# A change to a kernel

A Trainium2 kernel in raw Bass. Each change is traced through the code before it is run; then its result is given, and at the end why.

## The inputs

From the reference program:

~~~python
kernel_name = 'mk_flamingo_gated_d1_seqx_r4_c9df8a'
~~~

The reference program's inputs, by name, type and shape:

~~~text
x: float32 [16, 128, 1024]
ctx_4096: float32 [16, 128, 1024]
g_xattn: float32 [1]
g_ffn: float32 [1]
L0_xattn_Wq: float32 [1024, 1024]
L0_xattn_bq: float32 [1024]
L0_xattn_Wk: float32 [1024, 1024]
L0_xattn_bk: float32 [1024]
L0_xattn_Wv: float32 [1024, 1024]
L0_xattn_bv: float32 [1024]
L0_xattn_interference: float32 [16, 4, 4]
L0_xattn_amp: float32 [1]
L0_xattn_Wo: float32 [1024, 1024]
L0_xattn_bo: float32 [1024]
L0_ffn_W_org: float32 [1024, 1024]
L0_ffn_lora_down: float32 [8, 1024, 64]
L0_ffn_lora_up: float32 [8, 64, 1024]
L0_ffn_lora_keys: float32 [8, 128]
L0_ffn_Wq: float32 [128, 1024]
~~~

## The kernel

This version passes the check below. Parts that the changes do not touch are left out, as marked.

~~~python
from contextlib import ExitStack
import concourse.bass as bass
from concourse import mybir
F32 = mybir.dt.float32
F32R = mybir.dt.float32r
ALU = mybir.AluOpType
ACT = mybir.ActivationFunctionType
AX = mybir.AxisListType
P = 128
EPS = 1e-5
class Job:
    def __init__(self, pe, dve, act=None, reads=0, pe_wait=None, act_wait=None, dve_wait=None,
                 act_pre=None, dve_pre=None):
        self.pe, self.dve, self.act, self.reads = pe, dve, act, reads
        self.pe_wait, self.act_wait, self.dve_wait = pe_wait, act_wait, dve_wait
        self.act_pre, self.dve_pre = act_pre, dve_pre
class Line:
    def __init__(self, banks, filled, scaled, emptied):
        self.banks, self.jobs = banks, []
        self.filled, self.scaled, self.emptied = filled, scaled, emptied
    def add(self, job):
        self.jobs.append(job)
        return len(self.jobs)
# ... lines 24 to 29 left out
    def run_tensor(self, pe):
        ring = len(self.banks)
# ... lines 32 to 62 left out
def build(nc, x, ctx_cols, g_xattn, g_ffn, wq, wk, wv, biases, interference, amp, wo_rows, bo,
          w_org_rows, down_rows, lora_up, keys_cols, w_key, out):
    NB, S, D = x.shape
    _, NH, NM = interference.shape
    DK = D // (NH * NM)
    HM = NH * NM
    NE, R, _ = lora_up.shape
    NK = w_key.shape[0]
    T = NB * S
    KC = D // P
    GB = 4
    NG = NB // GB
    GT = GB * S
    HALF = 512
    LC = NE * R // P
    STACK = 3 * DK
# ... lines 79 to 81 left out
    NOCT = HM // OCT
# ... lines 83 to 90 left out
    top = ExitStack()
    with top:
        def sem(name):
            return top.enter_context(nc.semaphore(name))
        def sb(name, shape, dt=F32, stack=top):
            return stack.enter_context(nc.sbuf_tensor(name, shape, dt))
        def arriving(name, rows, before=0):
            with ExitStack() as overlaid:
                if before:
                    sb(f"{name}_before", [P, before], stack=overlaid)
                tile = sb(name, [P, rows, D], stack=overlaid)
            return [tile[:, j, :] for j in range(rows)]
        banks = [top.enter_context(nc.psum_tensor(f"bank{i}", [P, HALF], F32)) for i in range(8)]
# ... lines 104 to 109 stand in the diff
        def link(ins):
            chain[0] += 1
            ins.then_inc(s_chain, 1)
            nc.vector.wait_ge(s_chain, chain[0])
# ... lines 114 to 117 left out
        def three_products(bank_ap, station, moving, chunks):
            last = None
            for i, k in enumerate(chunks):
# ... lines 121 to 123 left out
                last = nc.tensor.matmul(bank_ap, sl, mh, start=False, stop=(i == len(chunks) - 1))
# ... lines 125 to 138 left out
        with ExitStack() as overlaid:
            yin, raw_d = ([sb(f"{n}{i}", [P, D], F32, overlaid)[:] for i in range(2)] for n in ("yin", "raw_d"))
        early_q = {i: sb(f"early_q{i}", [ROWS, 2, 4, P], F32R) for i in (2, 3, 1)}
        early_k = {i: sb(f"early_k{i}", [ROWS, 4, P], F32R) for i in (2, 3)}
        KQ, EARLY = 6, 4
# ... lines 144 to 157 left out
        NRAW = 3
# ... lines 159 to 161 left out
        with ExitStack() as st, nc.Block() as block:
# ... lines 163 to 182 left out
            @block.gpsimd
# ... lines 184 to 188 left out
            @block.scalar
            def _(act):
                act.wait_ge(s_gate, 2 * 16)
                act.activation(gates[:], graw[:], ACT.Tanh).then_inc(s_g, 1)
# ... lines 193 to 198 stand in the diff
                dve.wait_ge(s_in, 2 * 16)
                link(dve.tensor_scalar(jrow[:], jrow[:], amp_col[:, 0:1], 0.1, ALU.mult, ALU.mult))
                link(dve.tensor_tensor(jrow[:], jrow[:], same[:].unsqueeze(1).to_broadcast([P, NH, NM]), ALU.add))
                by_head = mix[:].rearrange("r c (a d h x) -> r c h x a d", a=2, d=DK, h=2)
                for c in range(KC):
                    for h2 in range(2):
                        dve.tensor_tensor(
                            by_head[:, c, h2],
                            jrow[:, 2 * c + h2, :].rearrange("r (x a) -> r x a", a=2).unsqueeze(3).to_broadcast([P, 2, 2, DK]),
                            group[:, h2 * DK:(h2 + 1) * DK].unsqueeze(1).unsqueeze(1).to_broadcast([P, 2, 2, DK]), ALU.mult)
# ... lines 209 to 221 stand in the diff
                    self.plan.append((free - ahead, load))
                self.uses += 1
                return slot, lambda eng: eng.wait_ge(self.sems[slot], 16 * n)
            def release(self, slot, end):
                self.last[slot] = end
        def mixed_chunk(line, ring, w, c, w_hi, w_lo, reads=0):
            slot, landed = ring.take(w[c * P:(c + 1) * P, :])
            for half in range(2):
                def pe_fn(bank, half=half):
                    for q in range(4):
                        last = nc.tensor.matmul(bank[:, q * P:(q + 1) * P],
                                                ring.tiles[slot][:, (4 * half + q) * P:(4 * half + q + 1) * P],
                                                mix[:, c, :], start=True, stop=True)
                    return last
                hi = w_hi[:, 4 * half:4 * half + 4, c * P:(c + 1) * P]
                lo = w_lo[:, 4 * half:4 * half + 4, c * P:(c + 1) * P]
                end = line.add(Job(
                    pe_fn, lambda bank, hi=hi, lo=lo: split_lo(lo, bank[:].rearrange("p (q r) -> p q r", q=4), hi),
                    act=lambda bank, hi=hi: split_hi(hi, bank[:].rearrange("p (q r) -> p q r", q=4)),
                    pe_wait=landed, reads=reads))
            ring.release(slot, end)
            return end
        def split_chunk(line, ring, src, hi, lo, reads=0):
            slot, landed = ring.take(src)
            tile = ring.tiles[slot]
            def free(eng):
                if reads:
                    line.wait_filled(eng, reads)
                landed(eng)
            end = line.add(Job(None, lambda bank: split_lo(lo, tile[:], hi), act=lambda bank: split_hi(hi, tile[:]),
                               act_wait=free, dve_wait=landed))
            ring.release(slot, end)
            return end
        def transpose_jobs(line, tile, wait, hi, lo, sums=None):
            for half in range(2):
                def pe_fn(bank, half=half):
                    for q in range(4):
                        k = 4 * half + q
                        last = nc.tensor.transpose(bank[:, q * P:(q + 1) * P], tile[:, k * P:(k + 1) * P], ident[:])
                    return last
                part = slice(4 * half, 4 * half + 4)
                flat_hi = hi[:, part, :].rearrange("p a b -> p (a b)")
                flat_lo = lo[:, part, :].rearrange("p a b -> p (a b)")
                def empty(bank, part=part, flat_hi=flat_hi, flat_lo=flat_lo):
                    if sums is not None:
                        nc.vector.tensor_reduce(sums[:, part, :], bank[:].rearrange("p (q s) -> p q s", q=4),
                                                AX.X, ALU.add)
                    return split_lo(flat_lo, bank[:], flat_hi)
                end = line.add(Job(pe_fn, empty, act=lambda bank, flat_hi=flat_hi: split_hi(flat_hi, bank[:]),
                                   pe_wait=wait))
            return end
# ... lines 273 to 278 left out
        class LayerNorm:
            def __init__(self, tag, stack):
                self.stats = sb(f"ln_stats_{tag}", [P, 2, 6], F32, stack)
                self.mv = sb(f"ln_mv_{tag}", [P, 2], F32, stack)
                self.root, self.rstd, self.tmp = (sb(f"ln_{n}_{tag}", [P, 1], F32, stack) for n in ("root", "rstd", "tmp"))
                self.s_stat, self.s_root, self.s_done = (sem(f"s_ln_{n}_{tag}") for n in ("stat", "root", "done"))
            def vector_stages(self, n, tile, landed):
                def first_half(dve):
                    if n:
                        dve.wait_ge(self.s_done, n)
                    landed(dve)
                    dve.bn_stats(self.stats[:, 0, :], tile[:, 0:HALF])
                def variance(dve):
                    link(dve.bn_stats(self.stats[:, 1, :], tile[:, HALF:D]))
                    link(dve.bn_aggr(self.mv[:], self.stats[:]))
                    dve.tensor_scalar(self.mv[:, 1:2], self.mv[:, 1:2], EPS, None, ALU.add).then_inc(self.s_stat, 1)
                def inverse(dve):
                    dve.wait_ge(self.s_root, n + 1)
                    inverse_root(dve, self.mv[:, 1:2], self.root[:], self.rstd[:], self.tmp[:])
                def normalise(dve):
                    dve.tensor_scalar(tile[:], tile[:], self.mv[:, 0:1], self.rstd[:, 0:1],
                                      ALU.subtract, ALU.mult).then_inc(self.s_done, 1)
                return first_half, variance, inverse, normalise
            def vector_steps(self, n, tile, landed):
                def pre(dve):
                    for stage in self.vector_stages(n, tile, landed):
                        stage(dve)
                return pre
            def scalar_step(self, n):
                def pre(act):
                    act.wait_ge(self.s_stat, n + 1)
                    act.activation(self.root[:], self.mv[:, 1:2], ACT.Sqrt).then_inc(self.s_root, 1)
                return pre
            def done(self, n):
                return lambda eng: eng.wait_ge(self.s_done, n + 1)
        def run_phase(block, line, plan, stores_end=None):
            @block.sync
            def _(sp):
                for _, step in sorted(plan, key=lambda e: e[0]):
# ... lines 318 to 320 left out
            @block.tensor
            def _(pe):
                line.run_tensor(pe)
            @block.scalar
            def _(act):
                line.run_scalar(act)
# ... lines 327 to 333 stand in the diff
        with proj, ExitStack() as st:
            cT_hi, cT_lo, odd_hi, odd_lo = (
                half_place(place, i, P).rearrange("p (i k) c -> p i k c", i=GB)
# ... lines 337 to 340 left out
            spare = v_out[1][:].rearrange("p q a d -> p (q a d)")
            norm = LayerNorm("x", st)
            s_stage = [sem(f"s_stage{i}") for i in range(2)]
            s_vst = [sem(f"s_vst{i}") for i in range(2)]
            s_third, s_cleared, s_even, s_rows = (sem(n) for n in ("s_third", "s_cleared", "s_even", "s_rows"))
            line, plan = new_line("a"), []
            ring = RawRing(line, plan, raw, s_raw, preloaded=NRAW)
            def x_place(g):
                return (cT_hi, cT_lo) if g % 2 == 0 else (odd_hi, odd_lo)
            t_end, v_end = {}, {}
            def load_input(n):
                slot, free = n % 2, t_end.get(n - 2, 0)
                src = ctx_cols[n] if n < NB else x_t[(n - NB) * P:(n - NB + 1) * P, :]
                if n == 2:
                    plan.append((-1, lambda sp: sp.dma_start(spare, src).then_inc(s_third, 16)))
                    return spare, lambda eng: eng.wait_ge(s_third, 16)
                use = n // 2 + (slot == 1 or n < 2)
                def load(sp):
                    if n - 2 < NB:
                        sp.wait_ge(line.emptied, free)
# ... lines 361 to 388 left out
            def projection_job(weight_end, input_end, second_half, hi_in, lo_in, bias, scratch, c, g, lo_section):
# ... lines 390 to 396 left out
                def pe_fn(bank):
                    return three_products(
                        bank[:], lambda k: (w0_hi[:, k, c * P:(c + 1) * P], w0_lo[:, k, c * P:(c + 1) * P]),
                        moving, range(KC))
# ... lines 401 to 403 left out
                job = Job(
# ... lines 405 to 408 left out
                    reads=max(input_end, weight_end), act_wait=stage_free)
# ... lines 410 to 437 left out
                def pe_fn(bank):
                    return three_products(
                        bank[:], lambda k: (cT_hi[:, gslot, k, :], cT_lo[:, gslot, k, :]),
                        lambda k: (wv_hi[:, k, cols], wv_lo[:, k, cols]), range(KC))
# ... lines 442 to 525 left out
            for g in range(NG):
                for c in range(KC):
# ... lines 528 to 537 left out
                    if (g, c) == (NG - 1, 0):
# ... lines 539 to 543 left out
                        def store_rows(sp):
                            zeros, ones = (v[:].rearrange("p q a d -> p (q a d)") for v in v_out)
                            q_all = q_rows.rearrange("b c a r f -> (b c) (a r f)")
                            k_all = k_rows.rearrange("b c a r f -> (b c) (a r f)")
                            width, at = 4 * P, STACK
# ... lines 549 to 553 left out
                    if (g, c) == (NG - 1, 1):
                        def zero_first(dve):
                            line.wait_filled(dve, t_end[2 * NB - 1])
# ... lines 557 to 564 left out
                    if g == NG - 1 and KC - 1 - EARLY <= c < KC - 1:
                        def load_early(sp, o=c - (KC - 1 - EARLY)):
                            sp.wait_ge(s_cleared, EARLY)
                            sp.wait_ge(s_stage[o % 2], 96 * ((NG * KC + o) // 2 + 1))
# ... lines 569 to 575 left out
            def projected(eng):
                eng.wait_ge(project_line.emptied, len(project_line.jobs))
                for i in range(2):
                    eng.wait_ge(s_stage[i], 96 * NG * KC)
                    eng.wait_ge(s_vst[i], 16 * NB)
        wo_hi, wo_lo = place_a, place_c
        dn_hi, dn_lo = (half_place(place_b, i, NE * R) for i in range(2))
        with ExitStack() as overlaid:
            dn_raw = [sb(f"dn_raw{i}", [P, NE * R], F32, overlaid) for i in range(2)]
            bo_row = sb("bo_row", [P, D], F32, overlaid)
# ... lines 586 to 593 stand in the diff
            k_in = [first_k, second_k] + [early_k[i] for i in range(2, EARLY)] + [
                sb(f"k_in{i}", [ROWS, 4, P], F32R, st) for i in range(EARLY, KQ)]
            v_in = [v[:].rearrange("p (q a d) -> p q a d", a=2, d=32) for v in v_place]
            NPT = 5
            probT = [sb(f"probT{i}", [P, 2, 2, 2, P], F32, st) for i in range(NPT)]
            NS = 3
# ... lines 600 to 604 left out
            o_norm = sb("o_norm", [P, HALF], F32, st)
            oT_hi = [sb(f"oT_hi{i}", [P, 4, P], F32R, st) for i in range(2)]
            oT_lo = [sb(f"oT_lo{i}", [P, 4, P], F32R, st) for i in range(2)]
            xb = [sb(f"xb{i}", [P, D], F32, st) for i in range(2)]
# ... lines 609 to 615 stand in the diff
            s_xb = [[sem(f"s_xb{i}_{j}") for j in range(2)] for i in range(2)]
            s_x2st = [[sem(f"s_x2st{i}_{j}") for j in range(2)] for i in range(2)]
            s_dn = [sem(f"s_dn{i}") for i in range(2)]
            s_zero = [sem(f"s_zero{i}") for i in range(2)]
            (s_one, s_part, s_fold, s_max, s_nhi, s_nlo, s_two, s_exp, s_pv, s_s0, s_sum, s_o0, s_o, s_turn, s_rec, s_inv,
             s_n, s_ohi, s_olo, s_proj, s_y, s_x2, s_bo, s_bog, s_xbo, s_dhi, s_dlo) = (
                sem(n) for n in ("s_one", "s_part", "s_fold", "s_max", "s_nhi", "s_nlo", "s_two", "s_exp", "s_pv", "s_s0",
                                 "s_sum", "s_o0", "s_o", "s_turn", "s_rec", "s_inv", "s_n", "s_ohi", "s_olo", "s_proj",
                                 "s_y", "s_x2", "s_bo", "s_bog", "s_xbo", "s_dhi", "s_dlo"))
            OCTS, HALVES = NB * NOCT, 2 * NB
            LAG = 3
            FIRST_V, O_LAG = 4 + LAG, 9
            SLOTS = FIRST_V + 4 * (HALVES - 1) + O_LAG + 8
            def half_at(s, lag):
                h, rest = divmod(s - FIRST_V - lag, 4)
                return h if rest == 0 and 0 <= h < HALVES else None
            def proj_at(s):
                h, j = divmod(s - FIRST_V - O_LAG, 4)
# ... lines 634 to 640 stand in the diff
            @block.sync
            def _(sp):
# ... lines 643 to 648 stand in the diff
                def place_max(o):
                    sp.wait_ge(s_nlo, o + 1)
                    sp.dma_start(q_in[o % KQ][STACK:KROWS].rearrange("r a p (b t) -> r (a p b) t", t=32).bitcast(F32),
                                 neg[o % NS][:].bitcast(F32)).then_inc(s_neg[o % KQ], 16)
# ... lines 653 to 656 left out
                def load_first(i):
                    if i < 2:
                        sp.wait_ge(s_two, 2 * (OCTS - KQ + i) + 2)
                    if i == 2:
                        sp.wait_ge(s_dlo, KC)
                        for j in range(4):
                            sp.wait_ge(s_x2st[j % 2][j // 2], 2 * 16)
                    sp.dma_start(first_y[i], x_mid[i * P:(i + 1) * P, :]).then_inc(s_first[i], 16)
# ... lines 665 to 680 stand in the diff
                        sp.dma_start(raw_d[0][0:NK, 0:NE], keys_cols).then_inc(s_raw_d[0], 16)
                        sp.dma_start(raw_d[1], w_key).then_inc(s_raw_d[1], 16)
# ... lines 683 to 690 stand in the diff
                    b, k, slot = h // 2, 4 * (h % 2) + c, h % 2
                    cols = slice(out * HALF, (out + 1) * HALF)
                    if out == 0 and c == 0:
                        pe.wait_ge(s_olo, h + 1)
                    if c == 0 and h % 2 == 0 and b:
                        pe.wait_ge(s_y, 2 * (b - 1) + out + 1)
                    hi, lo = oT_hi[slot], oT_lo[slot]
                    pe.matmul(o_bank[out][:], hi[:, c, :], wo_hi[:, k, cols], start=(k == 0), stop=False)
                    pe.matmul(o_bank[out][:], hi[:, c, :], wo_lo[:, k, cols], start=False, stop=False)
                    last = pe.matmul(o_bank[out][:], lo[:, c, :], wo_hi[:, k, cols], start=False, stop=(k == KC - 1))
                    if c == 3:
                        last.then_inc(s_proj, 1)
                def first_pass(o, i):
                    if o < OCTS:
                        slot = o % KQ
                        if i == 0:
                            pe.wait_ge(s_kq[slot], 48 * (o // KQ + 1))
                            if o:
                                pe.wait_ge(s_max, o)
                        if o == 0:
                            pe.wait_ge(project_line.emptied, project_line.last_use(turn[i]))
                        for p in (2 * i, 2 * i + 1):
                            dst = one_bank[i][:].rearrange("k (a p q) -> k a p q", a=2, p=2)[:, :, p % 2, :]
                            last = pe.matmul(dst, k_in[slot][:, p, :], q_in[slot][:, :, p, :], start=True, stop=True,
                                             skip_group_check=True)
                        last.then_inc(s_one, 1)
# ... lines 717 to 721 left out
                def second_pass(o):
                    if 0 <= o < OCTS:
# ... lines 724 to 727 left out
                        for p in range(4):
# ... lines 729 to 731 left out
                            last = pe.matmul(dst, k_in[slot][:, p, :], q_in[slot][:, :, p, :], start=True, stop=True,
                                             skip_group_check=True)
                            if p % 2:
                                last.then_inc(s_two, 1)
                def values(h):
# ... lines 737 to 741 left out
                    for i in range(4):
                        o = 4 * h + i
                        for a in range(2):
                            for p in range(4):
                                last = pe.matmul(
# ... lines 747 to 765 left out
            def _(act):
                def gate(b, out):
# ... lines 768 to 770 left out
                    act.activation(gated[:], o_bank[out][:], ACT.Copy, scale=gates[:, 0:1]).then_inc(s_y, 1)
                def load_v(h):
                    b, cols = h // 2, slice(h % 2 * D, (h % 2 + 1) * D)
                    act.dma_start(v_place[b % 2][:, cols], v_pad[b * P:(b + 1) * P, cols]).then_inc(s_v[b % 2][h % 2], 16)
                def load_xb(b, out):
                    cols = slice(out * HALF, (out + 1) * HALF)
                    if b >= 2:
                        act.wait_ge(s_x2st[b % 2][out], 16 * (b // 2))
                    act.dma_start(xb[b % 2][:, cols], x_t[b * P:(b + 1) * P, cols]).then_inc(s_xb[b % 2][out], 16)
                def store_x2(b, out):
                    cols = slice(out * HALF, (out + 1) * HALF)
                    act.wait_ge(s_x2, 2 * b + out + 1)
                    act.dma_start(x_mid[b * P:(b + 1) * P, cols], xb[b % 2][:, cols]).then_inc(s_x2st[b % 2][out], 16)
# ... lines 784 to 786 left out
                for s in range(SLOTS):
# ... lines 788 to 791 left out
                    if h is not None:
                        act.wait_ge(s_pv, h + 1)
                        if h:
                            act.wait_ge(s_turn, h)
                        act.activation(raw_s[:], v_bank[1][:], ACT.Copy, scale=side[:, 0:1]).then_inc(s_s0, 1)
                    o = s - LAG
                    if 0 <= o < OCTS:
                        if o >= NPT:
                            act.wait_ge(s_pv, (o - NPT) // 4 + 1)
                        for i in range(2):
# ... lines 802 to 809 stand in the diff
                    h = half_at(s, 2)
                    if h is not None:
                        act.wait_ge(s_sum, h + 1)
                        if h:
                            act.wait_ge(s_n, h)
                        act.activation(raw_o[:], v_bank[0][:], ACT.Copy, scale=side[:, 0:1]).then_inc(s_o0, 1)
                    h = half_at(s, 6)
                    if h is not None:
                        act.wait_ge(s_n, h + 1)
# ... lines 819 to 840 left out
            def _(dve):
                def partial_max(o, i):
                    dve.wait_ge(s_one, 2 * o + i + 1)
                    dve.tensor_reduce(part[o % NS][:, :, 2 * i:2 * i + 2, :].rearrange("k a p b -> k a (p b)"),
                                      one_bank[i][:].rearrange("k (a b t) -> k a b t", a=2, t=32), AX.X, ALU.max,
                                      negate=True, apply_transpose=True).then_inc(s_part, 1)
                for s in range(SLOTS):
                    if s < OCTS:
                        at = s % NS
# ... lines 850 to 856 left out
                    if s == FIRST_V:
                        dve.wait_ge(s_bo, 16)
                        dve.tensor_scalar(bo_row[:], bo_row[:], gates[:, 0:1], None, ALU.mult).then_inc(s_bog, 1)
                    h = half_at(s, 4)
                    if h is not None:
                        dve.wait_ge(s_rec, 2 * h + 2)
                        if h:
                            dve.wait_ge(s_n, h)
                        dve.transpose(inv[:], rec[:].unsqueeze(3).to_broadcast([P, HALF // 32, 2, DK])).then_inc(s_inv, 1)
                    h = half_at(s, 1)
                    if h is not None:
                        dve.wait_ge(s_s0, h + 1)
                        dve.scalar_tensor_tensor(out=raw_s[:], in0=v_bank[0][:], scalar=side[:, 1:2], in1=raw_s[:],
                                                 op0=ALU.mult, op1=ALU.add).then_inc(s_sum, 1)
# ... lines 871 to 875 left out
                    if h is not None:
                        dve.wait_ge(s_turn, h + 1)
                        by_head = sums_t[:].rearrange("p (c a d) -> p c a d", a=2, d=DK)
                        for a in range(2):
                            dve.reciprocal(rec[:, :, a:a + 1], by_head[:, :, 1 - a, 0:1]).then_inc(s_rec, 1)
                        dve.wait_ge(s_o0, h + 1)
# ... lines 882 to 890 stand in the diff
                for i in range(EARLY, KQ):
                    pool.memset(q_in[i][:].bitcast(F32), 0.0).then_inc(s_zero[i % 2], 1)
                def add_gated(b, out):
                    cols = slice(out * HALF, (out + 1) * HALF)
                    pool.wait_ge(s_y, 2 * b + out + 1)
                    pool.wait_ge(s_xbo, 2 * b + out + 1)
                    pool.tensor_tensor(xb[b % 2][:, cols], xb[b % 2][:, cols], gated[:], ALU.add).then_inc(s_x2, 1)
                def add_bias(b, out):
                    cols = slice(out * HALF, (out + 1) * HALF)
                    if out == 0:
                        pool.wait_ge(s_bog, 1)
                    pool.wait_ge(s_xb[b % 2][out], 16 * (b // 2 + 1))
                    pool.tensor_tensor(xb[b % 2][:, cols], xb[b % 2][:, cols], bo_row[:, cols], ALU.add).then_inc(s_xbo, 1)
                for s in range(SLOTS):
                    if s < OCTS:
                        at = s % NS
                        pool.wait_ge(s_max, s + 1)
                        if s >= NS:
                            pool.wait_ge(s_neg[(s - NS) % KQ], 16 * ((s - NS) // KQ + 1))
                        pool.tensor_copy(neg[at][0:32], negmax[at][:]).then_inc(s_nhi, 1)
# ... lines 911 to 915 left out
                    if h is not None:
# ... lines 917 to 920 left out
                        pool.tensor_tensor(o_norm[:], raw_o[:], inv[:], ALU.mult).then_inc(s_n, 1)
                    h = half_at(s, 7)
                    if h is not None:
# ... lines 924 to 927 left out
                    for out, lag in ((0, O_LAG + 3), (1, O_LAG + 5)):
                        h = half_at(s, lag)
                        if h is not None and h % 2:
# ... lines 931 to 953 stand in the diff
            score = sb("score", [GB, NE], F32, st)
            smax = sb("smax", [GB, 1], F32, st)
            expo = sb("expo", [GB, NE], F32, st)
            ssum = sb("ssum", [GB, 1], F32, st)
# ... lines 958 to 963 stand in the diff
            s_yin = [sem(f"s_yin{i}") for i in range(2)]
# ... lines 965 to 972 stand in the diff
            def slot_of(b):
                return b % GB + b // GB % 2
            def y_norm(n, job):
                b, slot, use = ARRIVAL[n], n % 2, (n - GB) // 2
                free = t_end[ARRIVAL[n - 2 if use else n - GB]]
                def load(sp):
                    line.wait_filled(sp, free)
                    sp.dma_start(yin[slot], x_mid[b * P:(b + 1) * P, :]).then_inc(s_yin[slot], 16)
                plan.append((free - 0.45, load))
                job.dve_pre = norm.vector_steps(n - GB, yin[slot], lambda dve: dve.wait_ge(s_yin[slot], 16 * (use + 1)))
                job.act_pre = norm.scalar_step(n - GB)
# ... lines 984 to 992 stand in the diff
                def both(pe):
                    landed(pe)
                    landed2(pe)
                def pe_fn(bank):
                    for k in range(KC):
                        last = nc.tensor.matmul(bank[:, k * NE:(k + 1) * NE], arrive[slot2][:, k * P:(k + 1) * P],
                                                arrive[slot][0:NK, 0:NE], start=True, stop=True)
                    return last
                end = line.add(Job(pe_fn, lambda bank: nc.vector.tensor_copy(key_w[:].rearrange("p k e -> p (k e)"),
                                                                             bank[:, 0:KC * NE]),
                                   pe_wait=both))
# ... lines 1004 to 1006 left out
            def up_chunk(k):
                plan.append((-0.4, lambda sp: sp.dma_start(
                    up_raw[k],
                    lora_up.rearrange("e r o -> (e r) o")[k * P:(k + 1) * P, :]).then_inc(s_up[k], 16)))
                def landed(eng):
                    eng.wait_ge(s_up[k], 16)
                return line.add(Job(
                    None, lambda bank: nc.vector.tensor_tensor(up_lo[:, k, :], up_raw[k],
# ... lines 1015 to 1026 stand in the diff
                    nc.vector.sem_inc(s_small, 1)
                    nc.vector.wait_ge(s_smalle, g + 1)
# ... lines 1029 to 1039 stand in the diff
                    for c in range(LC):
                        last = nc.tensor.matmul(bank[:, c * GB:(c + 1) * GB], flat[:, c * P:(c + 1) * P],
                                                ident[0:GB, 0:GB], start=True, stop=True)
                    return last
                return line.add(Job(spread_pe, lambda bank: nc.vector.tensor_copy(coefc[:].rearrange("p c b -> p (c b)"),
                                                                                  bank[:, 0:LC * GB]), reads=score_end))
            def group_end(g):
                return max(t_end[b] for b in range(g * GB, (g + 1) * GB))
            def h_job(g, c, coef_end):
                def pe_fn(bank):
                    return three_products(
                        bank[:], lambda k: (dn_hi[:, k, c * P:(c + 1) * P], dn_lo[:, k, c * P:(c + 1) * P]),
                        lambda k: (yT_hi[:, g % 2:g % 2 + GB, k, :], yT_lo[:, g % 2:g % 2 + GB, k, :]), range(KC))
                def hi_fn(bank):
                    for i in range(GB):
                        tok = slice(i * P, (i + 1) * P)
                        last = nc.scalar.activation(h_hi[:, c, tok], bank[:, tok], ACT.Copy, scale=coefc[:, c, i:i + 1])
                    return last
                def lo_fn(bank):
                    for i in range(GB):
                        tok = slice(i * P, (i + 1) * P)
                        last = nc.vector.scalar_tensor_tensor(
# ... lines 1062 to 1064 left out
                return line.add(Job(pe_fn, lo_fn, act=hi_fn, reads=group_end(g),
                                    act_wait=lambda act: act.wait_ge(line.emptied, coef_end)))
            out_end = {}
            def out_job(n, half, h_end):
                b, slot = OUT_ORDER[n], n % 2
                i, at, cols = b % GB, slot_of(b), slice(half * HALF, (half + 1) * HALF)
# ... lines 1071 to 1082 left out
                job = Job(
# ... lines 1084 to 1086 left out
                    reads=base_end, dve_wait=lambda dve: dve.wait_ge(s_xres[slot], 16 * (n // 2 + 1)))
                end = line.add(job)
                if half == 0:
                    def load(sp):
                        if n < 2:
                            sp.wait_ge(line.emptied, base_end)
# ... lines 1093 to 1096 left out
                else:
                    def store(sp):
                        sp.wait_ge(line.emptied, end)
                        sp.dma_start(out_t[b * P:(b + 1) * P, :], raw_d[slot]).then_inc(s_ost[slot], 16)
                    out_end[n] = end
                    plan.append((end + 0.6, store))
                return job
            def base_chunks(n):
                nonlocal chunk
                for _ in range(n):
                    end = split_chunk(line, ring, w_org_rows[chunk * P:(chunk + 1) * P, :], wg_hi[:, chunk, :], wg_lo[:, chunk, :])
                    chunk += 1
# ... lines 1109 to 1128 stand in the diff
                        y_norm(n + GB, carrier)
                        y_jobs(n + GB)
                    carrier = out_job(n, 0, h_end)
                    if more and i == GB - 1:
                        score_end = score_job(g + 1)
                    out_job(n, 1, h_end)
                    if more and i == GB - 1:
                        coef_end = spread_job(score_end)
            def stores_end(sp):
                for i in range(2):
                    sp.wait_ge(s_ost[i], 16 * (NB // 2))
            run_phase(block, line, plan, stores_end)
def kernel(**inputs):
# ... lines 1142 to 1173 left out
    for name, laid_out in laid.items():
        a = np.ascontiguousarray(laid_out)
        arrays[f"in_{name}"] = a
        args.append(nc.dram_tensor(f"in_{name}", a.shape, mybir.dt.from_np(a.dtype), kind="ExternalInput").ap())
    args.append(nc.dram_tensor("out_x", given["x"].shape, F32, kind="ExternalOutput").ap())
# ... lines 1179 to 1181 left out
~~~

## The check

Each version is built for the chip and then run in the instruction-level simulator with its race detector on. The run must end, and the outputs must be finite and agree with the reference within bounds. A version can fail by a data race, a semaphore race, a deadlock, NaN or inf, wrong values, a read of memory that it has not written, or a refusal by the build. The simulator fills memory that was never written with NaN and refuses most reads of bytes that still belong to an earlier tile.

## Change 1, to the kernel above

~~~diff
--- before.py
+++ after.py
@@ -104,6 +104,7 @@
         ident = sb("ident", [P, P])
         gates = sb("gates", [P, 2])
         side = sb("side", [P, 2])
+        ones = sb("ones", [P, 1])
         s_const = sem("s_const")
         s_chain = sem("s_chain")
         chain = [0]
@@ -193,6 +194,7 @@
             @block.vector
             def _(dve):
                 dve.wait_ge(s_id, 2)
+                dve.memset(ones[:], 1.0)
                 dve.tensor_reduce(group[:], ident[:].rearrange("p (g f) -> p g f", f=NM), AX.X, ALU.add)
                 dve.tensor_reduce(side[:], ident[:].rearrange("p (g h f) -> p h g f", h=2, f=DK), AX.XY, ALU.add)
                 dve.tensor_reduce(same[:], ident[:].rearrange("p (g f) -> p f g", f=NM), AX.X, ALU.add)
@@ -209,13 +211,15 @@
         class RawRing:
             def __init__(self, line, plan, tiles, sems, preloaded=0):
                 self.line, self.plan, self.tiles, self.sems = line, plan, tiles, sems
-                self.uses, self.last, self.preloaded = 0, {}, preloaded
+                self.uses, self.last, self.preloaded, self.guard = 0, {}, preloaded, {}
             def take(self, src, ahead=0.5):
                 slot, n = self.uses % len(self.tiles), self.uses // len(self.tiles) + 1
                 free = self.last.get(slot, 0)
                 def load(sp):
                     if free:
                         sp.wait_ge(self.line.emptied, free)
+                    elif slot in self.guard:
+                        self.guard[slot](sp)
                     dst = self.tiles[slot][0:src.shape[0], 0:src.shape[-1]]
                     sp.dma_start(dst, src).then_inc(self.sems[slot], 16)
                 if self.uses >= self.preloaded:
@@ -327,7 +331,7 @@
             @block.vector
             def _(dve):
                 line.run_vector(dve)
-        def new_line(tag):
+        def new_line(tag, banks=banks):
             return Line(banks, sem(f"s_filled_{tag}"), sem(f"s_scaled_{tag}"), sem(f"s_emptied_{tag}"))
         attend = top.enter_context(ExitStack())
         block = attend.enter_context(nc.Block())
@@ -586,8 +590,10 @@
         h_tiles = arriving("h_hi_first", 2)
         h_hi = sb("h_hi", [P, LC, GT], F32R)
         first_y = yin + h_tiles
+        first_norm = LayerNorm("c", top)
+        FIRST_ORDER = (2, 0, 1, 3)
         s_raw_d = [sem(f"s_raw_d{i}") for i in range(2)]
-        with attend, ExitStack() as st:
+        with ExitStack() as st:
             v_place = [sb(f"v_place{i}", [P, 2 * D], F32, st) for i in range(2)]
             q_in = [first_q] + [early_q[i] for i in range(1, EARLY)] + [
                 sb(f"q_in{i}", [ROWS, 2, 4, P], F32R, st) for i in range(EARLY, KQ)]
@@ -609,7 +615,7 @@
             gated = sb("gated", [P, HALF], F32, st)
             turn = [(len(project_line.jobs) - 2 + i) % len(banks) for i in range(len(banks))]
             one_bank, two_bank, v_bank, o_bank = ([banks[i] for i in turn[2 * j:2 * j + 2]] for j in range(4))
-            norm = LayerNorm("c", st)
+            norm = first_norm
             s_first = [sem(f"s_first{i}") for i in range(GB)]
             s_neg = [sem(f"s_neg{i}") for i in range(KQ)]
             s_v = [[sem(f"s_v{i}_{j}") for j in range(2)] for i in range(2)]
@@ -634,7 +640,7 @@
                 if not 0 <= h < HALVES or j == 3:
                     return []
                 return [(h, i // 4, i % 4) for i in ((0, 1, 2, 3, 4, 5, 6, 7)[8 * j // 3:8 * (j + 1) // 3])]
-            NORMS = [((2, 0, 1, 3)[j], OCTS + LAG + 1 + 4 * j) for j in range(GB)]
+            NORMS = list(zip(FIRST_ORDER, (OCTS + LAG + 1, OCTS + LAG + 3, OCTS + LAG + 5, OCTS + LAG + 9)))
             def dn_at(s):
                 h = half_at(s, 2)
                 return h // 2 - 1 if h is not None and h % 2 and 0 <= h // 2 - 1 < KC else None
@@ -643,6 +649,7 @@
                 def load_oct(o):
                     if o < KQ:
                         sp.wait_ge(s_zero[o % 2], 1)
+                        sp.wait_ge(s_stage[o % 2], 96 * ((NG * KC + o) // 2 + 1))
                     else:
                         sp.wait_ge(s_two, 2 * (o - KQ) + 2)
                     load_kq(sp, o, k_in[o % KQ], q_in[o % KQ], s_kq[o % KQ])
@@ -665,16 +672,16 @@
                 for s in range(SLOTS):
                     if 1 <= s <= OCTS:
                         place_max(s - 1)
-                    if s == EARLY - LAG:
+                    if s == KQ - LAG:
                         projected(sp)
                     if EARLY <= s + LAG < OCTS:
                         load_oct(s + LAG)
-                    if s == EARLY - LAG:
+                    if s == KQ - LAG:
                         sp.dma_start(bo_row[:], bo.partition_broadcast(P)).then_inc(s_bo, 16)
                     if s == OCTS - KQ + 4 + LAG:
                         for i in (2, 0, 1):
                             load_first(i)
-                    if s == FIRST_V + 4 * (HALVES - 1) + 9:
+                    if s == FIRST_V + 4 * (HALVES - 1) + 5:
                         sp.wait_ge(s_xbo, 2 * NB)
                         load_first(3)
                         sp.wait_ge(s_two, 2 * OCTS)
@@ -683,8 +690,6 @@
                     n = dn_at(s + 6)
                     if n is not None:
                         load_dn(n)
-                for i in range(4):
-                    sp.wait_ge(s_x2st[i % 2][i // 2], 16 * (NB // 2))
             @block.tensor
             def _(pe):
                 def project(h, out, c):
@@ -802,8 +807,8 @@
                             act.wait_ge(s_two, 2 * o + i + 1)
                             act.activation(probT[o % NPT][:, i].rearrange("k a p q -> k (a p q)"), two_bank[i][:],
                                            ACT.Exp).then_inc(s_exp, 1)
-                    if s < 4:
-                        load_v(s)
+                    if s in (3, 5, 8, 11):
+                        load_v((3, 5, 8, 11).index(s))
                     h = half_at(s, 0)
                     if h is not None and h + 4 < HALVES:
                         load_v(h + 4)
@@ -882,9 +887,10 @@
                         dve.scalar_tensor_tensor(out=raw_o[:], in0=v_bank[1][:], scalar=side[:, 1:2], in1=raw_o[:],
                                                  op0=ALU.mult, op1=ALU.add).then_inc(s_o, 1)
                     for n, (i, start) in enumerate(NORMS):
-                        if start <= s < start + 4:
+                        if start <= s < start + 2:
                             stages = norm.vector_stages(n, first_y[i], lambda dve: dve.wait_ge(s_first[i], 16))
-                            stages[s - start](dve)
+                            for stage in stages[2 * (s - start):2 * (s - start) + 2]:
+                                stage(dve)
             @block.gpsimd
             def _(pool):
                 project_line.wait_filled(pool, len(project_line.jobs))
@@ -931,23 +937,17 @@
                             add_gated(h // 2, out)
                     for out, lag in ((0, 2), (1, 8)):
                         h = half_at(s, lag)
-                        if h is not None and h % 2:
+                        if h is not None and h % 2 and (out == 0 or h < HALVES - 1):
                             add_bias(h // 2, out)
+                    if s == FIRST_V + 4 * (HALVES - 1) + 3:
+                        add_bias(NB - 1, 1)
                     n = dn_at(s - 1)
                     if n is not None:
                         pool.wait_ge(s_dhi, n + 1)
                         pool.tensor_tensor(dn_lo[:, n, :], dn_raw[n % 2][:], dn_hi[:, n, :].bitcast(F32),
                                            ALU.subtract).then_inc(s_dlo, 1)
-        with ExitStack() as st, nc.Block() as block:
+        with attend, ExitStack() as st:
             wg_hi, wg_lo = place_a, place_c
-            up_hi_tiles = arriving("up_hi_first", LC)
-            up_hi = sb("up_hi", [P, LC, D], F32R, st)
-            up_raw = arriving("up_raw", LC)
-            up_lo = sb("up_lo", [P, LC, D], F32R, st)
-            spare = arriving("spare_hi", 1, GB * D)
-            yT_hi = sb("yT_hi", [P, GB + 1, KC, P], F32R, st)
-            spare += arriving("spare_lo", 1, GB * D)
-            yT_lo = sb("yT_lo", [P, GB + 1, KC, P], F32R, st)
             key_w = sb("key_w", [P, KC, NE], F32, st)
             norm = LayerNorm("y", st)
             msum = sb("msum", [P, KC, GB], F32, st)
@@ -958,6 +958,14 @@
             coef = sb("coef", [GB, NE], F32, st)
             coefw = sb("coefw", [GB, NE, R], F32, st)
             coefc = sb("coefc", [P, LC, GB], F32, st)
+            spare = arriving("spare_hi", 1, GB * D)
+            yT_hi = sb("yT_hi", [P, GB + 1, KC, P], F32R, st)
+            spare += arriving("spare_lo", 1, GB * D)
+            yT_lo = sb("yT_lo", [P, GB + 1, KC, P], F32R, st)
+            up_hi_tiles = arriving("up_hi_first", LC)
+            up_hi = sb("up_hi", [P, LC, D], F32R, st)
+            up_raw = arriving("up_raw", LC)
+            up_lo = sb("up_lo", [P, LC, D], F32R, st)
             arrive = raw_d + spare + up_hi_tiles
             s_arrive = s_raw_d + [sem(f"s_arrive{i}") for i in range(2, len(arrive))]
             s_up = [sem(f"s_up{i}") for i in range(LC)]
@@ -965,8 +973,17 @@
             s_xres = [sem(f"s_xres{i}") for i in range(2)]
             s_ost = [sem(f"s_ost{i}") for i in range(2)]
             s_small, s_smalle = sem("s_small"), sem("s_smalle")
-            line, plan = new_line("d"), []
+            line, plan = new_line("d", one_bank + two_bank + v_bank + o_bank), []
             ring = RawRing(line, plan, arrive, s_arrive, preloaded=2)
+            def values_done(sp):
+                sp.wait_ge(s_pv, HALVES)
+            def normed_done(sp):
+                sp.wait_ge(s_n, HALVES)
+            def attended(sp):
+                for i in range(4):
+                    sp.wait_ge(s_x2st[i % 2][i // 2], 16 * (NB // 2))
+            ring.guard = {2: values_done, 3: values_done, 4: values_done, 5: normed_done, 6: normed_done, 7: attended}
+            plan.append((-0.45, attended))
             t_end = {}
             ARRIVAL = [g * GB + i for g in range(NG) for i in ((0, 1, 2, 3) if g % 2 == 0 else (3, 0, 1, 2))]
             OUT_ORDER = [g * GB + i for g in range(NG) for i in ((1, 2, 3, 0) if g % 2 == 0 else (0, 1, 2, 3))]
@@ -984,9 +1001,37 @@
             def y_jobs(n):
                 b = ARRIVAL[n]
                 at = slot_of(b)
-                tile, wait = (first_y[n], None) if n < GB else (yin[n % 2], norm.done(n - GB))
-                t_end[b] = transpose_jobs(line, tile, wait, yT_hi[:, at, :, :], yT_lo[:, at, :, :],
-                                          sums=msum[:, :, b % GB:b % GB + 1])
+                if n < GB:
+                    def wait(pe):
+                        pe.wait_ge(first_norm.s_done, FIRST_ORDER.index(n) + 1)
+                        if n == 1:
+                            pe.wait_ge(s_y, 2 * NB)
+                    tile, sums = first_y[n], None
+                else:
+                    tile, wait, sums = yin[n % 2], norm.done(n - GB), msum[:, :, b % GB:b % GB + 1]
+                t_end[b] = transpose_jobs(line, tile, wait, yT_hi[:, at, :, :], yT_lo[:, at, :, :], sums=sums)
+            def first_sums():
+                def ready(pe):
+                    pe.wait_ge(first_norm.s_done, GB)
+                def pe_fn(bank):
+                    for k in range(KC):
+                        for i in range(GB):
+                            last = nc.tensor.matmul(bank[:, k * GB + i:k * GB + i + 1], first_y[i][:, k * P:(k + 1) * P],
+                                                    ones[:], start=True, stop=True, skip_group_check=True)
+                    return last
+                return line.add(Job(pe_fn, lambda bank: nc.vector.tensor_copy(msum[:].rearrange("p k b -> p (k b)"),
+                                                                              bank[:, 0:KC * GB]), pe_wait=ready))
+            def first_scores():
+                def score_dve(bank):
+                    link(nc.vector.tensor_reduce(smax[:], bank[0:GB, 0:NE], AX.X, ALU.max, negate=True))
+                    return nc.vector.tensor_scalar(score[:], bank[0:GB, 0:NE], smax[:, 0:1], None, ALU.add)
+                return line.add(Job(score_pe, score_dve, reads=max(sums_end, key_end)))
+            def first_coefs():
+                def coef_dve(bank):
+                    link(nc.vector.reciprocal(ssum[:], ssum[:]))
+                    link(nc.vector.tensor_scalar(coef[:], expo[:], ssum[:, 0:1], None, ALU.mult))
+                    return nc.vector.tensor_copy(coefw[:], coef[:].unsqueeze(2).to_broadcast([GB, NE, R]))
+                return line.add(Job(None, coef_dve, dve_wait=lambda dve: dve.wait_ge(s_smalle, 1)))
             def key_jobs():
                 slot, landed = ring.take(keys_cols)
                 slot2, landed2 = ring.take(w_key)
@@ -1015,12 +1060,18 @@
                                                                up_hi[:, k, :].bitcast(F32), ALU.subtract),
                     act=lambda bank: nc.scalar.activation(up_hi[:, k, :], up_raw[k], ACT.Copy),
                     act_wait=landed, dve_wait=landed))
+            def score_pe(bank):
+                for k in range(KC):
+                    last = nc.tensor.matmul(bank[0:GB, 0:NE], msum[:, k, :], key_w[:, k, :],
+                                            start=(k == 0), stop=(k == KC - 1))
+                return last
+            def exponentials(act):
+                act.activation(expo[:], score[:], ACT.Exp, scale=1.0 / (S * NK ** 0.5),
+                               accum_out=ssum[:, 0:1]).then_inc(s_smalle, 1)
             def score_job(g):
-                def score_pe(bank):
-                    for k in range(KC):
-                        last = nc.tensor.matmul(bank[0:GB, 0:NE], msum[:, k, :], key_w[:, k, :],
-                                                start=(k == 0), stop=(k == KC - 1))
-                    return last
+                def scores_ready(act):
+                    act.wait_ge(s_small, g)
+                    exponentials(act)
                 def score_dve(bank):
                     link(nc.vector.tensor_reduce(smax[:], bank[0:GB, 0:NE], AX.X, ALU.max, negate=True))
                     link(nc.vector.tensor_scalar(score[:], bank[0:GB, 0:NE], smax[:, 0:1], None, ALU.add))
@@ -1029,11 +1080,8 @@
                     link(nc.vector.reciprocal(ssum[:], ssum[:]))
                     link(nc.vector.tensor_scalar(coef[:], expo[:], ssum[:, 0:1], None, ALU.mult))
                     return nc.vector.tensor_copy(coefw[:], coef[:].unsqueeze(2).to_broadcast([GB, NE, R]))
-                def exponentials(act):
-                    act.wait_ge(s_small, g + 1)
-                    act.activation(expo[:], score[:], ACT.Exp, scale=1.0 / (S * NK ** 0.5),
-                                   accum_out=ssum[:, 0:1]).then_inc(s_smalle, 1)
-                return line.add(Job(score_pe, score_dve, reads=max(group_end(g), key_end), act_pre=exponentials))
+                return line.add(Job(score_pe, score_dve, reads=max(group_end(g), key_end),
+                                    act_pre=scores_ready))
             def spread_job(score_end):
                 flat = coefw[:].rearrange("b e r -> b (e r)")
                 def spread_pe(bank):
@@ -1109,20 +1157,30 @@
                 return end
             chunk = 0
             key_end = key_jobs()
-            for n in range(GB):
-                y_jobs(n)
-            score_end = score_job(0)
-            base_chunks(1)
+            sums_end = first_sums()
+            y_jobs(0)
+            scores_end = first_scores()
+            y_jobs(1)
+            def first_exponentials(act):
+                act.wait_ge(line.emptied, scores_end)
+                exponentials(act)
+            line.jobs[-1].act_pre = first_exponentials
+            y_jobs(2)
+            score_end = first_coefs()
+            y_jobs(3)
             coef_end = spread_job(score_end)
+            base_chunks(2)
             for g in range(NG):
                 for c in range(LC):
                     h_end = h_job(g, c, coef_end)
-                    carrier = line.jobs[-1]
+                    if c < LC - 1 or g:
+                        carrier = line.jobs[-1]
                     if g == 0:
-                        base_end = base_chunks(1 if c == 0 else 2)
-                if g == 0:
-                    for k in range(LC):
-                        h_end = up_chunk(k)
+                        if c < 2:
+                            base_end = base_chunks(3)
+                        else:
+                            for k in ((0, 1, 2), (3,))[c - 2]:
+                                h_end = up_chunk(k)
                 for i in range(GB):
                     n, more = g * GB + i, g + 1 < NG
                     if more:
~~~

### Trace

1. Hunks in order.
 - New `ones` [P,1], memset on Vector.
 - `RawRing.guard`: a semaphore wait for a slot's first load.
 - `new_line` takes a bank list.
 - `first_norm` moves to `top`; `FIRST_ORDER` is added; the attention scope no longer closes `attend`.
 - `NORMS` starts become +1, +3, +5, +9, with two stages per slot.
 - `load_oct` gains an `s_stage` wait; `projected(sp)` moves from s=1 to s=3.
 - The load of row 3 moves from +9 to +5; the final `s_x2st` waits leave the attention phase.
 - `load_v` moves to s=3, 5, 8, 11.
 - `add_bias(NB-1,1)` moves to +3.
 - The last phase shares the block, reorders its tiles and gains guards for slots 2–7.
 - First-group sums, scores and coefficients become separate jobs; base and up chunks are re-spaced.

2. `ones`. `dve.memset(ones[:], 1.0)` precedes every use. Its reader, the matmul in `first_sums`, waits `first_norm.s_done` ≥ GB, incremented by later Vector work. The Trainium skill's PSUM page calls VectorE's queue strict FIFO, so the memset is ordered first. `store_rows` binds its own local `ones`; no clash. Both operands are F32: lhsT [128 tokens,128], rhs [128,1], one PSUM column. With `start=True` each time, bits are cleared but data is kept, and nothing accumulates. Column k*GB+i matches `"p k b"`, and `first_y[i]` holds row block i.

3. Shared block. Can last-phase tiles overwrite live attention tiles, now that the block-end barrier is gone? The layout is estimated with D=1024, KC=8, DK=16, LC=4. Attention: `v_place` 0–16 KiB, two `q_in` to 24, two `k_in` to 28, five `probT` to 48, then the small maximum tiles and 2 KiB work tiles, with `oT` and `xb` above. Last phase: small tiles about 2.6 KiB (`coefw` 2 KiB), `yT_hi` to about 22.6, `yT_lo` to about 42.6, `up_hi` to about 58.6, `up_lo` to about 74.6. Lines 600–604 are left out, so positions above 48 KiB are approximate.

4. `yT` and the small tiles lie over `v_place`, `q_in`, `k_in` and `probT`, whose last readers are PE matmuls. ACT and Vector write after `filled` of a later PE job, and matmuls complete in program order. That closes these overlaps.

5. Ring slots. Slot 2 (last 4 KiB of `yT_hi`) and slot 3 (last of `yT_lo`) wait `s_pv` ≥ HALVES: the PE readers are finished. Slot 4, about 42.6–46.6, is `probT`: the same. Slots 5 and 6, about 46.6–54.6, reach the maximum tiles, `raw_o`, `raw_s` and sums; they wait `s_n` ≥ HALVES, whose producer reads `raw_o` and `inv`. `o_norm` is read after `s_n`; by the estimate it starts near 57 KiB, in slot 7, which waits `attended`, the final x2 stores. `up_raw` is planned at -0.4, behind `attended` at -0.45. The first loads sort at -0.5 in slot order, so SP meets values, normed, attended. None of these waits depends on a later SP action.

6. Banks. The new list gives key→one0, sums→one1, y0→two0/two1, scores→v0, y1→v1/o0. One banks: the last `s_neg` that PE waits for comes from `place_max`, behind Pool's last `s_nlo` and so behind Vector's last `s_max`. Two banks: their last ACT reads are the exponentials that fill the `probT` consumed by the last values. v0/v1: is scores ordered after the attention reads? It has `reads=max(sums_end, key_end)`; the sums copy on Vector follows the last `raw_o` operation there, which waited `s_o0`. For o banks y1 waits `pe.wait_ge(s_y, 2 * NB)`, incremented by ACT's last gated read. Covered, provided lines 32–62 turn `reads` into an `emptied` wait, as their use implies.

7. Score semaphores. `first_exponentials` waits `emptied` ≥ `scores_end`, then `s_smalle`=1; `first_coefs` waits 1. For g=1, `s_small` becomes 1, ACT waits g=1, `s_smalle` becomes 2, and Vector waits g+1=2. The counts agree. ACT's pre-step sits on y1's second half, and Vector has finished scores by then without needing it: no cycle.

8. Chunks: 2+3+3=8, slots 2,3 | 4,5,6 | 7,0,1. `up_hi[:,0]` overlays slot 4: could ACT overwrite it while Vector still reads chunk 2? From chunk 2 to up0 the distance was 8 jobs and is 8 now; slot 5 stays 8, slots 6 and 7 go from 7 to 8. `y_norm` puts `scalar_step` on the c=2 h job, so before up0 ACT waits `s_stat`, which Vector raises there after chunk 7; no spacing shrank. `base_end` is chunk 7, and the last `h_end` is up3. The carrier for g=0 is the c=2 h job; its `yin` loads wait for y transposes that follow sums on PE.

9. Norm stages. First half and variance in one slot, inverse and normalise in the next, is the sequence `vector_steps` runs. Starts 4, 6, 8, 12 past OCTS do not overlap. ACT's step lies in left-out lines; the printed late-slot ACT waits (`s_sum` at lag 2, `s_n` at lag 6) trace to Vector work ahead of each blocked inverse, so no cycle appears.

10. `load_oct(4)` and `(5)` now precede `projected`. `s_zero` follows `project_line.wait_filled` over all jobs, so PE is finished with that memory. The new `s_stage` wait matches the `load_early` formula, with o=4, 5 continuing it. What the projection phase kept under `k_in[4]` and `k_in[5]` is partly in left-out lines.

11. `load_v`: values run at s=7, 11, 15, 19; loads at 3, 5, 8, 11 precede or equal their slots, and `load_v(4)` at s=7 uses a different semaphore from h=2. `add_bias` near the end: (NB-2,1) at +0, (NB-1,0) at +2, (NB-1,1) at +3, so `s_xbo` keeps its order. It waits `s_xb`; the ACT line issuing that load is left out. Row 3 at +5 waits `s_xbo` = 2*NB, already reachable from +3.

12. Weighing: no printed line yields a certain fault. The riskiest access is the load of base chunks over attention work tiles without a barrier; the guards `values_done`, `normed_done` and `attended` close it under the estimated layout. Residual risk lies in `k_in[4]`/`k_in[5]` bytes and in the `s_xb` issue slot. The forecast is a pass, with a data race the likeliest alternative.

Verdict before the run: it passes the check (chance of passing: 75 in 100).

### Result

The version passed the check. It also gave the right result on a Trainium2 chip.

## Why change 1 passed

A near version read memory that it had not written, or went out of bounds:

~~~text
RuntimeError: Attempt to read data for sbuf tensor xb1 (id: 93) accessed memory that's potentially conflicting with
  - key_w (line 96, 
~~~

From that version to this one:

~~~diff
--- before.py
+++ after.py
@@ -949,12 +949,4 @@
         with attend, ExitStack() as st:
             wg_hi, wg_lo = place_a, place_c
-            spare = arriving("spare_hi", 1, GB * D)
-            yT_hi = sb("yT_hi", [P, GB + 1, KC, P], F32R, st)
-            spare += arriving("spare_lo", 1, GB * D)
-            yT_lo = sb("yT_lo", [P, GB + 1, KC, P], F32R, st)
-            up_hi_tiles = arriving("up_hi_first", LC)
-            up_hi = sb("up_hi", [P, LC, D], F32R, st)
-            up_raw = arriving("up_raw", LC)
-            up_lo = sb("up_lo", [P, LC, D], F32R, st)
             key_w = sb("key_w", [P, KC, NE], F32, st)
             norm = LayerNorm("y", st)
@@ -967,4 +959,12 @@
             coefw = sb("coefw", [GB, NE, R], F32, st)
             coefc = sb("coefc", [P, LC, GB], F32, st)
+            spare = arriving("spare_hi", 1, GB * D)
+            yT_hi = sb("yT_hi", [P, GB + 1, KC, P], F32R, st)
+            spare += arriving("spare_lo", 1, GB * D)
+            yT_lo = sb("yT_lo", [P, GB + 1, KC, P], F32R, st)
+            up_hi_tiles = arriving("up_hi_first", LC)
+            up_hi = sb("up_hi", [P, LC, D], F32R, st)
+            up_raw = arriving("up_raw", LC)
+            up_lo = sb("up_lo", [P, LC, D], F32R, st)
             arrive = raw_d + spare + up_hi_tiles
             s_arrive = s_raw_d + [sem(f"s_arrive{i}") for i in range(2, len(arrive))]
@@ -983,6 +983,5 @@
                 for i in range(4):
                     sp.wait_ge(s_x2st[i % 2][i // 2], 16 * (NB // 2))
-            ring.guard = {2: values_done, 3: values_done, 4: values_done, 5: values_done,
-                          6: normed_done, 7: normed_done}
+            ring.guard = {2: values_done, 3: values_done, 4: values_done, 5: normed_done, 6: normed_done, 7: attended}
             plan.append((-0.45, attended))
             t_end = {}
~~~

The change puts the last phase in the attention block, so its tiles take bytes of attention tiles without a block end between. The place most likely to break is a small tile or ring slot written while attention still uses those bytes.

The near version allocated `key_w` after `up_lo`, high in the stack. Its message says a read of `xb1` met bytes conflicting with `key_w`. The key job is the first job and waits only for its loads and bank; `xb[1]` is still read by `add_gated` and `store_x2`; the last `add_bias` is over by then, since SP issues the key loads after `sp.wait_ge(s_xbo, 2 * NB)`. Nothing printed made the key copy wait for the other two; the reading instruction is not named.

Here `key_w` and the other small tiles come first, at the bottom of the stack, where `v_place[0]` stood. Its readers are the value matmuls of an earlier batch on PE, so a later PE job's result reaches Vector after them. The high bytes go to `up_lo` and the `up_raw` arrivals, whose loads sort behind `plan.append((-0.45, attended))`.

The guards changed too: slot 5 went from `values_done` to `normed_done`, slot 7 from `normed_done` to `attended`. No run shows either guard change alone; the message concerns `key_w`. The rule, that bytes may be reused only after their last reader, comes from the message and the code.

The trace in hindsight. The forecast was right. Steps 3 to 5 decided it: bottom placement over PE-read tiles, and guards for the slots. Step 4 treats the small tiles with `yT` and never singles out `key_w` as the earliest writer.

Step 9's "Starts 4, 6, 8, 12 past OCTS" is right: with `LAG = 3`, the offsets +1, +3, +5, +9 from `OCTS + LAG` are OCTS+4, +6, +8, +12.

Steps 3 and 5 rest on estimated byte positions, step 6 on the left-out body of `run_tensor`, step 8 on the left-out bodies of `run_scalar` and `run_vector`, step 9 on left-out ACT lines, steps 10 and 11 on unseen tiles and the `s_xb` load. The pass settles these doubts for the simulator; the chip gave the right result in its own run.

To carry over. When two phases that reuse the same SBUF bytes lose the block end between them, list for each new tile its first writer and the last reader of the old bytes, beginning with the tile that is written earliest.
